# Wide-head attention stage: PSUM hand-over between the projection, value-product and output-product phases on the tensor engine

A Trainium2 kernel in raw Bass, reviewed for correctness before it was run.

## The reference

~~~python
import numpy as np
import jax
import jax.numpy as jnp
def _softmax(x, axis=-1):
    return jax.nn.softmax(x, axis=axis)
def _gelu(x):
    return jax.nn.gelu(x, approximate=True)
def _silu(x):
    return jax.nn.silu(x)
def _sigmoid(x):
    return jax.nn.sigmoid(x)
def _layernorm(x, axis=-1, eps=1e-05):
    m = jnp.mean(x, axis=axis, keepdims=True)
    v = jnp.var(x, axis=axis, keepdims=True)
    return (x - m) / jnp.sqrt(v + eps)
def _scatter_add(tgt, idx, src, axis=0):
    return tgt.at[idx].add(src)
def _segment_sum(src, seg, n):
    return jax.ops.segment_sum(src, seg, n)
kernel_name = 'mk_flamingo_gated_d2_seqx_r4_914268'
def setup_inputs(seed: int=0):
    np.random.seed(seed)
    _w = jnp.asarray
    def _rec_inputs():
        import jax
        import jax.numpy as jnp
        _rk = jax.random.key(seed)
        x = 0.0002417 + 0.9998 * jax.random.normal(jax.random.fold_in(_rk, 1), (8, 512, 256), jnp.float32)
        _lenS = 512 - jax.random.randint(jax.random.fold_in(_rk, 7), (8,), 0, max(1, 512 // 4) + 1, jnp.int32)
        _lenS2 = 1601 - jax.random.randint(jax.random.fold_in(_rk, 8), (8,), 0, max(1, 1601 // 4) + 1, jnp.int32)
        _ctx_1024P = jax.random.normal(jax.random.fold_in(_rk, 11), (8, 16, 256), jnp.float32)
        _ctx_1024c = jax.random.dirichlet(jax.random.fold_in(_rk, 511), 0.3 * jnp.ones((16,), jnp.float32), (8, 1601))
        _ctx_1024t = jnp.einsum('bsk,bkd->bsd', _ctx_1024c, _ctx_1024P)
        _ctx_1024t = _ctx_1024t * jax.lax.rsqrt(jnp.mean(jnp.square(_ctx_1024t)) + 1e-12) * 0.953939
        ctx_1024 = 7.22013e-05 + 1.00017 * (_ctx_1024t + 0.3 * jax.random.normal(jax.random.fold_in(_rk, 611), (8, 1601, 256), jnp.float32))
        _g = jax.random.normal(jax.random.fold_in(_rk, 9001), (2, 2), jnp.float32)
        _g = jnp.sign(_g) * jnp.maximum(jnp.abs(_g), 1.0) + (_g == 0) * 1.0
        g_xattn = _g[0]
        g_ffn = _g[1]
        return (x, ctx_1024, g_xattn, g_ffn)
    x, ctx_1024, g_xattn, g_ffn = _rec_inputs()
    def _L0_xattn_setup():
        import jax, jax.numpy as jnp
        import numpy as np
        EMBED_DIM = 256
        NUM_HEADS = 16
        HEAD_DIM = EMBED_DIM // NUM_HEADS
        key = jax.random.key(seed)
        ks = jax.random.split(key, 8)
        B, S, D = (4, 512, EMBED_DIM)
        scale = 1.0 / np.sqrt(D)
        return {'values': jax.random.normal(ks[0], (B, S, D), jnp.float32), 'keys': jax.random.normal(ks[1], (B, S, D), jnp.float32), 'query': jax.random.normal(ks[2], (B, S, D), jnp.float32), 'Wv': jax.random.normal(ks[3], (D, D), jnp.float32) * scale, 'Wk': jax.random.normal(ks[4], (D, D), jnp.float32) * scale, 'Wq': jax.random.normal(ks[5], (D, D), jnp.float32) * scale, 'Wo': jax.random.normal(ks[6], (D, D), jnp.float32) * scale, 'bo': jnp.zeros((D,), jnp.float32)}
    _L0_xattn_all = _L0_xattn_setup()
    _L0_xattn_in = {k: v for k, v in _L0_xattn_all.items() if k in ('Wv', 'Wk', 'Wq', 'Wo', 'bo')}
    del _L0_xattn_all
    def _L0_ffn_setup():
        import jax, jax.numpy as jnp
        import numpy as np
        NUM_EXPERTS = 4
        key = jax.random.key(seed)
        ks = jax.random.split(key, 8)
        B, L, H = (8, 512, 256)
        F = 4 * H
        s = 0.02
        x = jax.random.normal(ks[0], (B, L, H), dtype=jnp.float32)
        Wr = jax.random.normal(ks[1], (H, NUM_EXPERTS), dtype=jnp.float32) * s
        br = jnp.zeros((NUM_EXPERTS,), dtype=jnp.float32)
        We1 = jax.random.normal(ks[2], (NUM_EXPERTS, H, F), dtype=jnp.float32) * s
        be1 = jnp.zeros((NUM_EXPERTS, F), dtype=jnp.float32)
        We2 = jax.random.normal(ks[3], (NUM_EXPERTS, F, H), dtype=jnp.float32) * s
        be2 = jnp.zeros((NUM_EXPERTS, H), dtype=jnp.float32)
        return {'x': x, 'Wr': Wr, 'br': br, 'We1': We1, 'be1': be1, 'We2': We2, 'be2': be2}
    _L0_ffn_all = _L0_ffn_setup()
    _L0_ffn_in = {k: v for k, v in _L0_ffn_all.items() if k in ('Wr', 'br', 'We1', 'be1', 'We2', 'be2')}
    del _L0_ffn_all
    def _L1_xattn_setup():
        import jax, jax.numpy as jnp
        import numpy as np
        E = 256
        R = 16
        B = 4
        S = 512
        key = jax.random.key(seed)
        ks = jax.random.split(key, 12)
        inp = {'query': jax.random.normal(ks[0], (B, S, E), jnp.float32), 'key': jax.random.normal(ks[1], (B, S, E), jnp.float32), 'value': jax.random.normal(ks[2], (B, S, E), jnp.float32), 'Q_weight': jax.random.normal(ks[3], (E, E), jnp.float32) / np.sqrt(E), 'K_weight': jax.random.normal(ks[4], (E, E), jnp.float32) / np.sqrt(E), 'V_weight': jax.random.normal(ks[5], (E, E), jnp.float32) / np.sqrt(E), 'Q_A': 0.02 * jax.random.normal(ks[6], (R, E), jnp.float32), 'Q_B': 0.02 * jax.random.normal(ks[7], (E, R), jnp.float32), 'K_A': 0.02 * jax.random.normal(ks[8], (R, E), jnp.float32), 'K_B': 0.02 * jax.random.normal(ks[9], (E, R), jnp.float32), 'V_A': 0.02 * jax.random.normal(ks[10], (R, E), jnp.float32), 'V_B': 0.02 * jax.random.normal(ks[11], (E, R), jnp.float32), 'O_weight': jax.random.normal(jax.random.fold_in(key, 99), (E, E), jnp.float32) / np.sqrt(E)}
        return inp
    _L1_xattn_all = _L1_xattn_setup()
    _L1_xattn_in = {k: v for k, v in _L1_xattn_all.items() if k in ('Q_weight', 'K_weight', 'V_weight', 'Q_A', 'Q_B', 'K_A', 'K_B', 'V_A', 'V_B', 'O_weight')}
    del _L1_xattn_all
    def _L1_ffn_setup():
        import jax, jax.numpy as jnp
        import numpy as np
        TOPK = 8
        BN_EPS = 1e-05
        key = jax.random.key(seed)
        ks = jax.random.split(key, 5)
        b, n, d = (2, 256, 256)
        h, nk, kd = (8, 64, 128)
        ne = nk * nk
        scale = 0.02
        return {'inputs': jax.random.normal(ks[0], (b, n, d), jnp.float32), 'gamma': jnp.ones((d,), jnp.float32), 'beta': jnp.zeros((d,), jnp.float32), 'w_q': jax.random.normal(ks[1], (2 * h * kd, d), jnp.float32) * scale, 'keys': jax.random.normal(ks[2], (h, nk, 2, kd), jnp.float32) * scale, 'key_in': jax.random.normal(ks[3], (ne, d), jnp.float32) * scale, 'key_out': jax.random.normal(ks[4], (ne, d), jnp.float32) * scale}
    _L1_ffn_all = _L1_ffn_setup()
    _L1_ffn_in = {k: v for k, v in _L1_ffn_all.items() if k in ('gamma', 'beta', 'w_q', 'keys', 'key_in', 'key_out')}
    del _L1_ffn_all
    return {'x': x, 'ctx_1024': ctx_1024, 'g_xattn': g_xattn, 'g_ffn': g_ffn, 'L0_xattn_Wv': _L0_xattn_in['Wv'], 'L0_xattn_Wk': _L0_xattn_in['Wk'], 'L0_xattn_Wq': _L0_xattn_in['Wq'], 'L0_xattn_Wo': _L0_xattn_in['Wo'], 'L0_xattn_bo': _L0_xattn_in['bo'], 'L0_ffn_Wr': _L0_ffn_in['Wr'], 'L0_ffn_br': _L0_ffn_in['br'], 'L0_ffn_We1': _L0_ffn_in['We1'], 'L0_ffn_be1': _L0_ffn_in['be1'], 'L0_ffn_We2': _L0_ffn_in['We2'], 'L0_ffn_be2': _L0_ffn_in['be2'], 'L1_xattn_Q_weight': _L1_xattn_in['Q_weight'], 'L1_xattn_K_weight': _L1_xattn_in['K_weight'], 'L1_xattn_V_weight': _L1_xattn_in['V_weight'], 'L1_xattn_Q_A': _L1_xattn_in['Q_A'], 'L1_xattn_Q_B': _L1_xattn_in['Q_B'], 'L1_xattn_K_A': _L1_xattn_in['K_A'], 'L1_xattn_K_B': _L1_xattn_in['K_B'], 'L1_xattn_V_A': _L1_xattn_in['V_A'], 'L1_xattn_V_B': _L1_xattn_in['V_B'], 'L1_xattn_O_weight': _L1_xattn_in['O_weight'], 'L1_ffn_gamma': _L1_ffn_in['gamma'], 'L1_ffn_beta': _L1_ffn_in['beta'], 'L1_ffn_w_q': _L1_ffn_in['w_q'], 'L1_ffn_keys': _L1_ffn_in['keys'], 'L1_ffn_key_in': _L1_ffn_in['key_in'], 'L1_ffn_key_out': _L1_ffn_in['key_out']}
def reference(x, ctx_1024, g_xattn, g_ffn, L0_xattn_Wv, L0_xattn_Wk, L0_xattn_Wq, L0_xattn_Wo, L0_xattn_bo, L0_ffn_Wr, L0_ffn_br, L0_ffn_We1, L0_ffn_be1, L0_ffn_We2, L0_ffn_be2, L1_xattn_Q_weight, L1_xattn_K_weight, L1_xattn_V_weight, L1_xattn_Q_A, L1_xattn_Q_B, L1_xattn_K_A, L1_xattn_K_B, L1_xattn_V_A, L1_xattn_V_B, L1_xattn_O_weight, L1_ffn_gamma, L1_ffn_beta, L1_ffn_w_q, L1_ffn_keys, L1_ffn_key_in, L1_ffn_key_out):
    import jax
    import jax.numpy as jnp
    def _L0_xattn_ref(values, keys, query, Wv, Wk, Wq, Wo, bo):
        import jax, jax.numpy as jnp
        import numpy as np
        EMBED_DIM = 256
        NUM_HEADS = 16
        HEAD_DIM = EMBED_DIM // NUM_HEADS
        N = query.shape[0]
        H, Dh = (NUM_HEADS, HEAD_DIM)
        v = (values @ Wv.T).reshape(N, -1, H, Dh)
        k = (keys @ Wk.T).reshape(N, -1, H, Dh)
        q = (query @ Wq.T).reshape(N, -1, H, Dh)
        energy = jnp.einsum('nqhd,nkhd->nhqk', q, k)
        attn = jax.nn.softmax(energy / jnp.sqrt(jnp.float32(EMBED_DIM)), axis=3)
        out = jnp.einsum('nhql,nlhd->nqhd', attn, v).reshape(N, -1, H * Dh)
        return out @ Wo.T + bo
    def _L0_ffn_ref(x, Wr, br, We1, be1, We2, be2):
        import jax, jax.numpy as jnp
        import numpy as np
        NUM_EXPERTS = 4
        logits = jnp.einsum('blh,he->ble', x, Wr) + br
        top_expert = jnp.argmax(logits, axis=-1)
        mask = jax.nn.one_hot(top_expert, NUM_EXPERTS, dtype=x.dtype)
        out = jnp.zeros_like(x)
        for e in range(NUM_EXPERTS):
            h1 = jax.nn.relu(jnp.einsum('blh,hf->blf', x, We1[e]) + be1[e])
            oe = jnp.einsum('blf,fh->blh', h1, We2[e]) + be2[e]
            out = out + mask[..., e:e + 1] * oe
        return out
    def _L1_xattn_ref(query, key, value, Q_weight, K_weight, V_weight, Q_A, Q_B, K_A, K_B, V_A, V_B, O_weight):
        import jax, jax.numpy as jnp
        import numpy as np
        E = 256
        R = 16
        B = 4
        S = 512
        embed_dim = Q_weight.shape[0]
        Q = jnp.einsum('bse,fe->bsf', query, Q_weight) + jnp.einsum('bse,re->bsr', query, Q_A) @ Q_B.T
        K = jnp.einsum('bse,fe->bsf', key, K_weight) + jnp.einsum('bse,re->bsr', key, K_A) @ K_B.T
        V = jnp.einsum('bse,fe->bsf', value, V_weight) + jnp.einsum('bse,re->bsr', value, V_A) @ V_B.T
        scores = jnp.einsum('bqe,bke->bqk', Q, K) / jnp.sqrt(jnp.float32(embed_dim))
        attn = jax.nn.softmax(scores, axis=-1)
        out = jnp.einsum('bqk,bke->bqe', attn, V)
        return jnp.einsum('bse,fe->bsf', out, O_weight)
    def _L1_ffn_ref(inputs, gamma, beta, w_q, keys, key_in, key_out):
        import jax, jax.numpy as jnp
        import numpy as np
        TOPK = 8
        BN_EPS = 1e-05
        b, n, d = inputs.shape
        h, nk, _, kd = keys.shape
        k = TOPK
        x = inputs.reshape(b * n, d)
        mu = jnp.mean(x, axis=0)
        var = jnp.mean(jnp.square(x - mu), axis=0)
        xn = (x - mu) * jax.lax.rsqrt(var + BN_EPS) * gamma + beta
        q = (xn @ w_q.T).reshape(b, n, 2, h, kd).transpose(2, 0, 1, 3, 4)
        sim = jnp.einsum('pbnhd,hkpd->pbnhk', q, keys)
        s, i = jax.lax.top_k(sim, k)
        sx, sy = (s[0], s[1])
        ix, iy = (i[0], i[1])
        all_scores = (sx[..., :, None] + sy[..., None, :]).reshape(b, n, h, k * k)
        all_idx = (ix[..., :, None] * nk + iy[..., None, :]).reshape(b, n, h, k * k)
        scores, pk = jax.lax.top_k(all_scores, k)
        idx = jnp.take_along_axis(all_idx, pk, axis=-1)
        w_down = key_in[idx]
        w_up = key_out[idx]
        o = jnp.einsum('bnd,bnhkd->bnhk', inputs, w_down)
        o = jax.nn.gelu(o, approximate=False) * jax.nn.softmax(scores, axis=-1)
        return jnp.einsum('bnhk,bnhkd->bnd', o, w_up)
    x = x + jnp.tanh(g_xattn[0]) * _L0_xattn_ref(ctx_1024, ctx_1024, _layernorm(x, axis=-1), L0_xattn_Wv, L0_xattn_Wk, L0_xattn_Wq, L0_xattn_Wo, L0_xattn_bo)
    x = x + jnp.tanh(g_ffn[0]) * _L0_ffn_ref(_layernorm(x, axis=-1), L0_ffn_Wr, L0_ffn_br, L0_ffn_We1, L0_ffn_be1, L0_ffn_We2, L0_ffn_be2)
    x = x + jnp.tanh(g_xattn[1]) * _L1_xattn_ref(_layernorm(x, axis=-1), ctx_1024, ctx_1024, L1_xattn_Q_weight, L1_xattn_K_weight, L1_xattn_V_weight, L1_xattn_Q_A, L1_xattn_Q_B, L1_xattn_K_A, L1_xattn_K_B, L1_xattn_V_A, L1_xattn_V_B, L1_xattn_O_weight)
    x = x + jnp.tanh(g_ffn[1]) * _L1_ffn_ref(_layernorm(x, axis=-1), L1_ffn_gamma, L1_ffn_beta, L1_ffn_w_q, L1_ffn_keys, L1_ffn_key_in, L1_ffn_key_out)
    return x
_drawn_inputs = setup_inputs
def setup_inputs(seed=0):
    import zlib
    import numpy as np
    out = dict(_drawn_inputs(seed))
    spreads = {'g_ffn': (-1.0, 0.6),
     'L0_xattn_bo': (0.0, 0.1),
     'L0_ffn_br': (0.0, 0.1),
     'L0_ffn_be1': (0.0, 0.278),
     'L0_ffn_be2': (0.0, 0.1),
     'L1_ffn_gamma': (1.0, 0.6),
     'L1_ffn_beta': (0.0, 0.8)}
    factors = {'L1_xattn_Q_A': 8.0,
     'L1_xattn_Q_B': 8.0,
     'L1_xattn_K_A': 8.0,
     'L1_xattn_K_B': 8.0,
     'L1_xattn_V_A': 5.654,
     'L1_xattn_V_B': 5.213,
     'L1_ffn_w_q': 8.0,
     'L1_ffn_keys': 8.0,
     'L1_ffn_key_in': 8.0,
     'L1_ffn_key_out': 8.0}
    for name, (base, spread) in spreads.items():
        noise = np.random.default_rng([zlib.crc32(name.encode()), seed]).standard_normal(out[name].shape)
        drawn = base * np.exp(spread * noise) if base else spread * noise
        out[name] = jnp.asarray(drawn.astype(out[name].dtype))
    for name, factor in factors.items():
        out[name] = (out[name] * factor).astype(out[name].dtype)
    return out
~~~

## The kernel before

This version failed with a data race:

~~~text
PsumBankConflict: PSUM bank conflict (core 0): PE WRITE(aw_psw) and the earlier DVE READ(aw_psw) both use PSUM bank 6, partitions 0-31, and nothing orders them: the earlier instruction is DVE instruction #1988 and engine PE is only synchronized with DVE instructions through #1983. Two engines may not access one 2048-byte PSUM bank within the same 32-partition quadrant at the same time, reads included and whether or not their bytes overlap (here partitions 0-127 on DVE and 0-127 on PE): the bank is one single-ported RAM per partition and the hardware does not arbitrate. On trn2 the NEFF runs to completion and NRT reports TRAINIUM_NC_ERROR_TYPE_PSUM_COLLISION (NRT_EXEC_COMPLETED_WITH_ERR, code 1004), a colliding read can return corrupted data and a colliding Activation or DVE write is mostly dropped; measured for every pairing of a PE write, an Activation read or write and a DVE read or write in one block, clean across quadrants and across banks. Order the two with a semaphore wait, or put them on different banks. (neuron-cc's scheduler fences such pairs, in a pass concourse does not run; Tile serializes the accesses to each PSUM bank.)
[cut]
~~~

Parts that the change does not touch are left out, as marked.

~~~python
from contextlib import ExitStack
import concourse.bass as bass
from concourse import mybir
F32 = mybir.dt.float32
BF16 = mybir.dt.bfloat16
F16 = mybir.dt.float16
U32 = mybir.dt.uint32
I32 = mybir.dt.int32
ALU = mybir.AluOpType
ACT = mybir.ActivationFunctionType
AX = mybir.AxisListType
P = 128
B, S, D = 8, 512, 256
KEYS = 1601
KC = D // P
QT = S // P
NT = B * QT
KT = -(-KEYS // P)
H, DH = 16, 16
HG = 4
G = H // HG
LN_EPS = 1e-5
# ... lines 23 to 26 left out
KEY_SPANS = spans(KEYS, 512)
# ... lines 28 to 36 left out
class Stage:
# ... lines 38 to 43 left out
    def sb(self, name, shape, dt=F32):
        return self.ctx.enter_context(self.nc.sbuf_tensor(f"{self.name}_{name}", shape, dt))
    def ps(self, name, shape, dt=F32):
        return self.ctx.enter_context(self.nc.psum_tensor(f"{self.name}_{name}", shape, dt))
# ... lines 48 to 62 left out
def project(nc, sem, t):
    PB = 2
    chunks = [("k", m, a, n) for m in range(KC) for a, n in KEY_SPANS] + [("q", m, 0, S) for m in range(KC)]
    NCH, RING = len(chunks), 4
    NKC = KC * len(KEY_SPANS)
    with Stage(nc, "pj") as st:
# ... lines 69 to 85 left out
        NSTORE = 3 + 3 + 1
# ... lines 87 to 258 left out
Q_PART = [0, 1, 0, 1, 2, 0]
K_PART = [0, 0, 1, 1, 0, 2]
TERMS = DH * len(Q_PART)
STACK = TERMS + 3
MAX_PARTS = 4
MAX_ROWS = DH * MAX_PARTS
def attend_heads(nc, sem, t):
    SLOTS = G
    PRING, SBANKS, MBANKS = 8, 3, 2
    NST = KT * HG
    MSPAN = 512
    NFULL, REST = KEYS // MSPAN, KEYS % MSPAN
    NM = NFULL + 1
    max_jobs = [(p, q, c) for p in range(HG // 2) for q in range(QT) for c in range(NFULL)]
    max_jobs += [(p, None, NFULL) for p in range(HG // 2)]
    SCALE = 1.0 / float(D) ** 0.5
    UNITS = B * G
    NLOAD = 2 * len(Q_PART) + 2 * MAX_PARTS
    INVERT_IN, INVERT_AT = 3, (14, 16, 18)
    TURN_AT = 10
    BETWEEN = 2
    NJ = len(max_jobs)
    PER_STEP = NJ // KT
    assert NJ == PER_STEP * KT and QT * REST <= MSPAN
    EARLY = PER_STEP * (KT + 1 - TURN_AT)
    TURN_BEHIND = TURN_AT * HG
# ... lines 285 to 291 left out
    with Stage(nc, "at") as st:
# ... lines 293 to 339 left out
        with nc.Block() as block:
# ... lines 341 to 537 left out
            def _(dve):
# ... lines 539 to 571 left out
                OWN = 2
# ... lines 573 to 581 left out
            def _(pool):
# ... lines 583 to 624 left out
                PER_UNIT = -(-len(blocks) // (UNITS - 4))
# ... lines 626 to 645 left out
E = 4
F = 4 * D
FC = F // P
TOK = 256
TQ = TOK // P
FULL_BLOCKS = B * S // TOK
MAX_BLOCKS = FULL_BLOCKS + E - 1
REGION = B * S + TOK
def route(nc, sem, t, st):
    NO, NX = 4, 4
# ... lines 656 to 863 left out
def experts(nc, sem, t):
    with Stage(nc, "ex") as stage:
# ... lines 866 to 872 left out
        HB = 4
# ... lines 874 to 908 left out
                                                      t["ident"][:, :])
                    ins.then_inc(turned, 1)
                turn(0)
                for e in range(E):
                    with pe.Fori(first[e], first[e + 1]) as n:
                        def up_product(c):
                            pe.wait_ge(relud, n * FC + c + 1)
                            for k in range(KC):
                                ins = nc.tensor.matmul(ps_h[:, c % HB, 0:TOK], w1[:, e, k, c * P:c * P + P], xsT[:, k, :],
                                                       start=k == 0, stop=k == KC - 1)
                            ins.then_inc(up, 1)
                        def down_product(c):
                            pe.wait_ge(relud, n * FC + c + 1 + HB)
                            for q in range(TQ):
                                ins = nc.tensor.matmul(ps_o[:, q, 0:D], hid[:, c, q * P:q * P + P], w2[:, e, c, :],
                                                       start=c == 0, stop=c == FC - 1)
                            ins.then_inc(down, 1)
                        pe.wait_ge(xsT_ready, n + 2)
                        for c in range(FC + 2):
                            if c < FC:
                                up_product(c)
                            if c == FC // 2:
                                turn(n + 1)
                            if c == 2:
                                pe.wait_ge(y_ready, n + 1)
                            if c >= 2:
                                down_product(c - 2)
            @block.scalar
            def _(act):
                act.sem_inc(relud, HB)
                act.sem_inc(down, 1)
                act.wait_ge(w_in, 16 * (2 * E + 2))
                first = starts(act)
                for e in range(E):
                    with act.Fori(first[e], first[e + 1]) as n:
                        act.wait_ge(down, n * FC + 1)
                        for c in range(FC):
                            act.wait_ge(up, n * FC + c + 1)
                            nc.scalar.activation(hid[:, c, :], ps_h[:, c % HB, 0:TOK], ACT.Relu,
                                                 bias=b1[:, e * FC + c:e * FC + c + 1]).then_inc(relud, 1)
                        act.wait_ge(y_ready, n + 2)
                        act.dma_start(t["ys_dram"][bass.ds(n, 1)].rearrange("a (k p) d -> p (a k) d", p=P),
                                      y[:, :, :]).then_inc(y_stored, 16)
                act.wait_ge(y_stored, first[E] * 16 + 1)
                gate(act, t["act_gate"])
            @block.vector
            def _(dve):
                dve.sem_inc(xsT_ready, 1)
                dve.sem_inc(y_ready, 1)
                dve.sem_inc(y_stored, 1)
                dve.wait_ge(w_in, 16 * (2 * E + 2))
                first = starts(dve)
                dve.wait_ge(turned, 2)
                nc.vector.tensor_copy(xsT[:, :, :], ps_t[:, :, :]).then_inc(xsT_ready, 1)
                for e in range(E):
                    with dve.Fori(first[e], first[e + 1]) as n:
                        dve.wait_ge(turned, n + 3)
                        dve.wait_ge(up, n * FC + FC)
                        nc.vector.tensor_copy(xsT[:, :, :], ps_t[:, :, :]).then_inc(xsT_ready, 1)
                        dve.wait_ge(down, n * FC + FC + 1)
                        dve.wait_ge(y_stored, n * 16 + 1)
                        nc.vector.tensor_tensor(y[:, :, :], ps_o[:, :, 0:D],
                                                b2[:, e, :].unsqueeze(1).broadcast_to([P, TQ, D]), ALU.add).then_inc(y_ready, 1)
def attend_wide(nc, sem, t):
    SCALE = 1.0 / float(D) ** 0.5
    RING = 4
    NORMS_AT, OUT_AT, MIX_AT, LAST_AT = 4, 1, 7, 9
    ROWS_AT, TOTAL_AT = (4, 9), 6
    order = [("next", 0), ("next", 1)]
    for b in range(B):
        order += [("next", b + 2)] * (b + 2 < B) + [("last", b - 2)] * (b >= 2)
    order += [("last", B - 2), ("last", B - 1)]
    nth = {job: n + 1 for n, job in enumerate(order)}
    with Stage(nc, "aw") as st:
        ctxT, ctx = t["wide_ctxT"], (t["wide_ctx"], st.sb("ctx1", [P, KT, D]))
        amat, cmat = t["amat"], t["cmat"]
        xn, xnT, gT = st.sb("xn", [P, QT, D]), st.sb("xnT", [P, KC, S]), st.sb("gT", [P, 2, KC, S])
        sT, uT = st.sb("sT", [P, 2, KT, S]), st.sb("uT", [P, KC, S])
        top, total, rows = st.sb("top", [P, S]), st.sb("total", [P, S]), st.sb("rows", [P, QT, P])
        ones, peak, fac = st.sb("ones", [P, P]), st.sb("peak", [P, QT]), st.sb("fac", [P, QT])
        stats, mv = st.sb("stats", [P, QT, 6]), st.sb("mv", [P, QT, 2])
        ve, sd, rstd = st.sb("ve", [P, QT]), st.sb("sd", [P, QT]), st.sb("rstd", [P, QT])
        y = st.sb("y", [P, QT, D])
        xl, xlT = st.sb("xl", [P, QT, D]), t["heads0"]
        ps_s, ps_p, ps_w = st.ps("pss", [P, RING, 512]), st.ps("psp", [P, 2, 4, P]), st.ps("psw", [P, KC, 512])
        y_in, y_used = sem("aw_y"), sem("aw_y_used")
        ctxT_in, ctx_in = t["wide_ctxT_in"], t["wide_ctx_in"]
        own, normed, var, sdr = sem("aw_own"), sem("aw_normed"), sem("aw_var"), sem("aw_sd")
        s_mm, s_out, s_max = sem("aw_s_mm"), sem("aw_s_out"), sem("aw_s_max")
        peaks_mm, peaked, shifted, expd, summed = (sem(f"aw_{n}") for n in ("peaks_mm", "peaked", "shifted", "exp", "summed"))
        n_turned, xnT_out, a_mm, gT_out = (sem(f"aw_{n}") for n in ("n_turned", "xnT_out", "a_mm", "gT_out"))
        u_mm, uT_out, o_mm, o_out = (sem(f"aw_{n}") for n in ("u_mm", "uT_out", "o_mm", "o_out"))
        l_turned, l_out, l_counted, l_stored = (sem(f"aw_last_{n}") for n in ("turned", "out", "counted", "stored"))
        def slot(b, kt):
            return (b * (KT + 1) + kt) % RING
        def turned_max(b):
            return 2 + 3 * (b - 1) + 1 if b else 1
        def max_rows(b):
            return turned_max(b) + 1
        def sums_mm(b):
            return 2 + 3 * (b + 1) if b < B - 1 else 2 + 3 * (B - 1) + 1
        u_at = [ps_w[:, :, :]] * (B - 1) + [ps_s[:, 0:KC, :]]
        with nc.Block() as block:
            @block.sync
            def _(sp):
                def rows_in(b):
                    sp.wait_ge(ctx_in, 32 * b)
                    sp.dma_start(ctx[b % 2][:, 0:KT - 1, :], t["ctx_in"][b, 0:(KT - 1) * P].rearrange("(k p) d -> p k d", p=P))\
                        .then_inc(ctx_in, 16)
                    sp.dma_start(ctx[b % 2][0:key_rows(KT - 1), KT - 1, :], t["ctx_in"][b, (KT - 1) * P:KEYS]).then_inc(ctx_in, 16)
                def last_out(b):
                    sp.wait_ge(l_out, b + 1)
                    sp.dma_start(t["x_dram"][bass.ds(b * QT, QT)].rearrange("q p d -> p q d"),
                                 t["x"][:, bass.ds(b * QT, QT), :]).then_inc(l_stored, 16)
                    for k in range(KC):
                        sp.dma_start(t["xT_dram"][bass.ds(b * QT, QT), :, k, :].rearrange("q p n -> p q n"),
                                     xlT[:, k, :].rearrange("p (q n) -> p q n", n=P)).then_inc(l_stored, 16)
                sp.sem_inc(l_stored, 1)
                rows_in(1)
                for b in range(B):
                    if b >= 3:
                        last_out(b - 3)
                    if b + 2 < B:
                        sp.wait_ge(s_mm, (b + 1) * KT)
                        wide_turned_in(sp, t, b + 2, b % 2)
                    if 1 <= b < B - 1:
                        sp.wait_ge(u_mm, b)
                        rows_in(b + 1)
                for b in range(B - 3, B):
                    last_out(b)
                sp.wait_ge(l_stored, 16 * (1 + KC) * B + 1)
            @block.tensor
            def _(pe):
                def turn_norms(b):
                    pe.wait_ge(normed, nth["next", b] * QT)
                    for k in range(KC):
                        for q in range(QT):
                            ins = nc.tensor.transpose(ps_p[:, k, q, :], xn[:, q, k * P:k * P + P], t["ident"][:, :])
                    ins.then_inc(n_turned, 1)
                def turn_last(b):
                    pe.wait_ge(normed, nth["last", b] * QT)
                    for k in range(KC):
                        for q in range(QT):
                            ins = nc.tensor.transpose(ps_p[:, k, q, :], xl[:, q, k * P:k * P + P], t["ident"][:, :])
                    ins.then_inc(l_turned, 1)
                def a_product(b):
                    pe.wait_ge(xnT_out, b + 1)
                    if b >= 3:
                        pe.wait_ge(o_out, b - 2)
                    for m in range(KC):
                        for k in range(KC):
                            ins = nc.tensor.matmul(ps_w[:, m, :], amat[:, k, m * P:m * P + P], xnT[:, k, :],
                                                   start=k == 0, stop=k == KC - 1)
                    ins.then_inc(a_mm, 1)
                def score_tile(b, kt):
                    r = key_rows(kt)
                    if kt >= RING:
                        pe.wait_ge(s_out, b * KT + kt - RING + 1)
                    elif kt == RING - 1:
                        pe.wait_ge(shifted, b * KT)
                    elif b:
                        pe.wait_ge(s_out, b * KT)
                    for k in range(KC):
                        ins = nc.tensor.matmul(ps_s[0:r, slot(b, kt), :], ctxT[:, b % 2, k, kt * P:kt * P + r], gT[:, b % 2, k, :],
                                               start=k == 0, stop=k == KC - 1)
                    ins.then_inc(s_mm, 1)
                def turn_top(b):
                    pe.wait_ge(s_max, (b + 1) * (KT - 1))
                    pe.wait_ge(xnT_out, min(b + 2, B))
                    if b >= 3:
                        pe.wait_ge(l_out, b - 2)
                    for q in range(QT):
                        ins = nc.tensor.transpose(ps_p[:, 0, q, :], top[:, q * P:q * P + P], t["ident"][:, :])
                    ins.then_inc(peaks_mm, 1)
                def spread_rows(b):
                    pe.wait_ge(peaked, b + 1)
                    pe.wait_ge(s_out, b * KT + KT - RING + 1)
                    nc.tensor.matmul(ps_s[:, slot(b, KT), :], ones[:, :], rows[:, :, :].rearrange("p q n -> p (q n)"),
                                     start=True, stop=True).then_inc(peaks_mm, 1)
                def sums(b):
                    pe.wait_ge(summed, (b + 1) * (KT - 1))
                    for q in range(QT):
                        ins = nc.tensor.matmul(ps_p[:, 1, 0, q:q + 1], total[:, q * P:q * P + P], ones[:, 0:1], start=True, stop=True)
                    ins.then_inc(peaks_mm, 1)
                def u_tile(b, m, kt):
                    r = key_rows(kt)
                    if m == 0:
                        pe.wait_ge(expd, b * KT + kt + 1)
                    return nc.tensor.matmul(u_at[b][:, m, :], ctx[b % 2][0:r, kt, m * P:m * P + P], sT[0:r, b % 2, kt, :],
                                            start=kt == 0, stop=kt == KT - 1)
                def out_product(b):
                    pe.wait_ge(uT_out, b + 1)
                    for q in range(QT):
                        for k in range(KC):
                            ins = nc.tensor.matmul(ps_w[:, q // 2, (q % 2) * D:(q % 2) * D + D], uT[:, k, q * P:q * P + P],
                                                   cmat[:, k, :], start=k == 0, stop=k == KC - 1)
                    ins.then_inc(o_mm, 1)
                def u_ready(b):
                    pe.wait_ge(ctx_in, 32 * (b + 1))
                    pe.wait_ge(gT_out, min(b + 3, B))
                turn_norms(0)
                a_product(0)
                for b in range(B):
                    pe.wait_ge(gT_out, b + 1)
                    pe.wait_ge(ctxT_in[b % 2], (b // 2) * 16 + 16)
                    for kt in range(KT):
                        score_tile(b, kt)
                        if kt == OUT_AT and b >= 2:
                            out_product(b - 2)
                        if kt == NORMS_AT and b + 1 < B:
                            turn_norms(b + 1)
                        if kt == MIX_AT and b + 1 < B:
                            a_product(b + 1)
                        if kt == LAST_AT and b >= 3:
                            pe.wait_ge(xnT_out, min(b + 2, B))
                            turn_last(b - 3)
                    if b == 0:
                        turn_top(0)
                        spread_rows(0)
                        continue
                    u_ready(b - 1)
                    for kt in range(KT):
                        u_tile(b - 1, 0, kt)
                        if kt == ROWS_AT[0]:
                            turn_top(b)
                        elif kt == ROWS_AT[1]:
                            spread_rows(b)
                    for kt in range(KT):
                        ins = u_tile(b - 1, 1, kt)
                        if kt == TOTAL_AT:
                            sums(b - 1)
                    ins.then_inc(u_mm, 1)
                u_ready(B - 1)
                pe.wait_ge(s_out, B * KT)
                pe.wait_ge(shifted, B * KT)
                for m in range(KC):
                    for kt in range(KT):
                        ins = u_tile(B - 1, m, kt)
                        if m == 0 and kt == ROWS_AT[0]:
                            out_product(B - 2)
                            pe.wait_ge(peaked, B)
                            turn_last(B - 3)
                        elif m == 1 and kt == ROWS_AT[1]:
                            pe.wait_ge(l_out, B - 2)
                            sums(B - 1)
                ins.then_inc(u_mm, 1)
                pe.wait_ge(normed, nth["last", B - 2] * QT)
                turn_last(B - 2)
                pe.wait_ge(o_out, B - 1)
                out_product(B - 1)
                pe.wait_ge(l_out, B - 1)
                turn_last(B - 1)
            @block.scalar
            def _(act):
                def root(n):
                    act.wait_ge(var, n)
                    nc.scalar.activation(sd[:, :], ve[:, :], ACT.Sqrt).then_inc(sdr, 1)
                def copy(dst, src, ready, n, done):
                    act.wait_ge(ready, n)
                    nc.scalar.activation(dst, src, ACT.Copy).then_inc(done, 1)
                def norms_out(b):
                    copy(xnT[:, :, :].rearrange("p k (q n) -> p k q n", n=P), ps_p[:, :, :, :], n_turned, b + 1, xnT_out)
                def last_out(b):
                    act.wait_ge(l_stored, b * 16 * (1 + KC) + 1)
                    act.wait_ge(l_counted, b + 1)
                    copy(xlT.rearrange("p k (q n) -> p k q n", n=P), ps_p[:, :, :, :], l_turned, b + 1, l_out)
                root(1)
                norms_out(0)
                copy(gT[:, 0, :, :], ps_w[:, :, :], a_mm, 1, gT_out)
                root(2)
                for b in range(B):
                    s = b % 2
                    if b >= 2:
                        act.wait_ge(u_mm, b - 1)
                        act.wait_ge(summed, (b - 1) * (KT - 1))
                    for kt in range(KT):
                        r = key_rows(kt)
                        act.wait_ge(s_mm, b * KT + kt + 1)
                        nc.scalar.activation(sT[0:r, s, kt, :], ps_s[0:r, slot(b, kt), :], ACT.Copy).then_inc(s_out, 1)
                        if kt == NORMS_AT + 1 and b + 1 < B:
                            norms_out(b + 1)
                        if kt == MIX_AT + 1 and b + 1 < B:
                            copy(gT[:, 1 - s, :, :], ps_w[:, :, :], a_mm, b + 2, gT_out)
                        if kt == LAST_AT + 1 and b >= 3:
                            last_out(b - 3)
                    for kt in range(KT):
                        r = key_rows(kt)
                        act.wait_ge(shifted, b * KT + kt + 1)
                        nc.scalar.activation(sT[0:r, s, kt, :], sT[0:r, s, kt, :], ACT.Exp, scale=SCALE).then_inc(expd, 1)
                    if b + 2 < B:
                        root(nth["next", b + 2])
                    if b >= 2:
                        root(nth["last", b - 2])
                    if b:
                        copy(uT[:, :, :], u_at[b - 1], u_mm, b, uT_out)
                last_out(B - 3)
                root(nth["last", B - 2])
                act.wait_ge(o_mm, B - 1)
                copy(uT[:, :, :], u_at[B - 1], u_mm, B, uT_out)
                last_out(B - 2)
                root(nth["last", B - 1])
                last_out(B - 1)
            @block.vector
            def _(dve):
                me = Own(dve, own)
                def norms(b):
                    dve.wait_ge(y_in, b * 16 * QT + 16 * QT)
                    tiles = t["x"][:, bass.ds(b * QT, QT), :]
                    me.then(nc.vector.scalar_tensor_tensor(tiles, y[:, :, :], t["gate_f"](0), tiles, ALU.mult, ALU.add))
                    dve.sem_inc(y_used, 1)
                    if b:
                        dve.wait_ge(n_turned, b)
                    norm_tiles(nc, dve, me, lambda q: t["x_tile"](b * QT + q), lambda q: xn[:, q, :],
                               stats, mv, ve, rstd, t["dve_gate"], var, (sdr, nth["next", b]), sd, normed)
                def last_norms(b):
                    if b:
                        dve.wait_ge(l_turned, b)
                    norm_tiles(nc, dve, me, lambda q: t["x_tile"](b * QT + q), lambda q: xl[:, q, :],
                               stats, mv, ve, rstd, t["dve_gate"], var, (sdr, nth["last", b]), sd, normed)
                def last_stats(b):
                    dve.wait_ge(l_out, b + 1)
                    gate(dve, t["dve_gate"])
                    for k in range(KC):
                        ins = nc.vector.bn_stats(t["bstats"][:, k, bass.ds(b, 1), :].rearrange("p a c -> p (a c)"), xlT[:, k, :])
                    ins.then_inc(l_counted, 1)
                def add_out(b):
                    dve.wait_ge(o_mm, b + 1)
                    for q in range(QT):
                        ins = nc.vector.scalar_tensor_tensor(t["x_tile"](b * QT + q),
                                                             ps_w[:, q // 2, (q % 2) * D:(q % 2) * D + D],
                                                             fac[:, q:q + 1], t["x_tile"](b * QT + q), ALU.mult, ALU.add)
                    ins.then_inc(o_out, 1)
                    dve.wait_ge(o_out, b + 1)
                def keep_max(b, kt):
                    r = key_rows(kt)
                    dve.wait_ge(s_out, b * KT + kt + 1)
                    if kt == 1:
                        before = sT[0:r, b % 2, 0, :]
                    else:
                        dve.wait_ge(s_max, b * (KT - 1) + kt - 1)
                        before = top[0:r, :]
                    nc.vector.tensor_tensor(top[0:r, :], before, sT[0:r, b % 2, kt, :], ALU.max).then_inc(s_max, 1)
                def find_peaks(b):
                    dve.wait_ge(peaks_mm, turned_max(b))
                    me.then(nc.vector.tensor_reduce(peak[:, :], ps_p[:, 0, :, :], AX.X, ALU.max))
                    nc.vector.tensor_tensor(rows[:, :, :], t["ident"][:, :].unsqueeze(1).broadcast_to([P, QT, P]),
                                            peak[:, :].unsqueeze(2).broadcast_to([P, QT, P]), ALU.mult).then_inc(peaked, 1)
                def shift(b, kt):
                    r = key_rows(kt)
                    nc.vector.tensor_tensor(sT[0:r, b % 2, kt, :], sT[0:r, b % 2, kt, :], ps_s[0:r, slot(b, KT), :],
                                            ALU.subtract).then_inc(shifted, 1)
                def invert(b):
                    dve.wait_ge(peaks_mm, sums_mm(b))
                    me.then(nc.vector.reciprocal(fac[:, :], ps_p[:, 1, 0, 0:QT]))
                    me.then(nc.vector.tensor_scalar(fac[:, :], fac[:, :], t["gate_x"](1), None, ALU.mult))
                me.then(nc.vector.memset(ones[:, :], 1.0))
                dve.sem_inc(y_used, 1)
                dve.sem_inc(l_counted, 1)
                norms(0)
                norms(1)
                for b in range(B):
                    for kt in range(1, KT):
                        keep_max(b, kt)
                        if kt == OUT_AT + 2 and b >= 2:
                            add_out(b - 2)
                    if b >= 3:
                        last_stats(b - 3)
                    find_peaks(b)
                    dve.wait_ge(peaks_mm, max_rows(b))
                    for kt in range(KT):
                        shift(b, kt)
                    if b:
                        invert(b - 1)
                    if b + 2 < B:
                        norms(b + 2)
                    if b >= 2:
                        last_norms(b - 2)
                last_stats(B - 3)
                add_out(B - 2)
                last_norms(B - 2)
                invert(B - 1)
                last_stats(B - 2)
                add_out(B - 1)
                last_norms(B - 1)
                last_stats(B - 1)
            @block.gpsimd
            def _(pool):
                def rows_from(b):
                    pool.wait_ge(y_used, b + 1)
                    for q in range(QT):
                        nc.gpsimd.indirect_dma_start(
                            out=y[:, q, :], out_offset=None, in_=t["ys_rows"],
                            in_offset=bass.IndirectOffsetOnAxis(ap=t["slots"][:, b * QT + q:b * QT + q + 1], axis=0)).then_inc(y_in, 16)
                def add_probs(b, kt):
                    r = key_rows(kt)
                    pool.wait_ge(expd, b * KT + kt + 1)
                    if kt == 1:
                        if b:
                            pool.wait_ge(peaks_mm, sums_mm(b - 1))
                        before = sT[0:r, b % 2, 0, :]
                    else:
# ... lines 1310 to 1319 left out
MH, NK, KD = 8, 64, 128
TOP = 8
SEL = MH * TOP
YH = NK // 2
HT = P // 2
def memory(nc, sem, t, out):
    TB = 16
    NB = HT // TB
    CRING = 2
    YB = 4
    ND = YH // YB
    WP = 2
    MB = 4
    RUN = 4
    NHOT = WP + MB
    QN = 2 + WP
    UP = 2.0 ** 15
    with Stage(nc, "mt") as st:
# ... lines 1338 to 1373 left out
        NSEL = 16
# ... lines 1375 to 1692 left out
def build(nc, ins, out, debug=None):
    with ExitStack() as ctx:
        def sem(name):
            return ctx.enter_context(nc.semaphore(name))
        bstats = ctx.enter_context(nc.sbuf_tensor("bstats_sb", [P, KC, B, 6], F32))
        x_life, stage_life = ctx.enter_context(ExitStack()), ctx.enter_context(ExitStack())
        ident = ctx.enter_context(nc.sbuf_tensor("ident_sb", [P, P], F32))
        gates = ctx.enter_context(nc.sbuf_tensor("gates_sb", [P, 4], F32))
        opened = ctx.enter_context(nc.sbuf_tensor("opened_sb", [P, 4], F32))
        mk = ctx.enter_context(nc.sbuf_tensor("mk", [P, KC, 2 * MH * NK], F32))
        gamma = ctx.enter_context(nc.sbuf_tensor("gamma", [P, KC], F32))
        beta = ctx.enter_context(nc.sbuf_tensor("beta", [P, KC], F32))
        amat = x_life.enter_context(nc.sbuf_tensor("amat", [P, KC, D], F32))
        cmat = x_life.enter_context(nc.sbuf_tensor("cmat", [P, KC, D], F32))
        x = x_life.enter_context(nc.sbuf_tensor("x_rows", [P, NT, D], F32))
        slots = x_life.enter_context(nc.sbuf_tensor("slots_sb", [P, NT], U32))
        keys = x_life.enter_context(nc.sbuf_tensor("keys", [P, 2 * MH, NK], F32))
        low = x_life.enter_context(nc.sbuf_tensor("low", [P, 2, D], F32))
        route_sb = {n: x_life.enter_context(nc.sbuf_tensor("early_" + n, shape, F32)) for n, shape in
                    (("wr", [P, KC, E]), ("br", [P, E]), ("iota_e", [P, E]), ("base0", [P, E]), ("before", [P, P]))}
        ring = stage_life.enter_context(nc.sbuf_tensor("ring", [P, 8, S], F32))
        quad = stage_life.enter_context(nc.sbuf_tensor("quad", [P, 4, S], F32))
        xs_dram = nc.dram_tensor("xs_dram", (E, REGION, D), F32, kind="Internal").ap()
        ys_dram = nc.dram_tensor("ys_dram", (MAX_BLOCKS, TOK, D), F32, kind="Internal").ap()
        t = {
# ... lines 1718 to 1729 left out
            "x_dram": nc.dram_tensor("x_dram", (NT, P, D), F32, kind="Internal").ap(),
            "xT_dram": nc.dram_tensor("xT_dram", (NT, P, KC, P), F32, kind="Internal").ap(),
# ... lines 1732 to 1739 left out
            "k_dram": nc.dram_tensor("k_dram", (B, 3, D, KEYS), BF16, kind="Internal").ap(),
            "q_dram": nc.dram_tensor("q_dram", (B, 3, D, S), BF16, kind="Internal").ap(),
            "v_dram": nc.dram_tensor("v_dram", (B, G, P, KT * HG * DH), F32, kind="Internal").ap(),
            "xs_dram": xs_dram, "xs_rows": xs_dram.rearrange("e n d -> (e n) d"), "slots": slots,
            "ys_dram": ys_dram, "ys_rows": ys_dram.rearrange("e n d -> (e n) d"),
            "o_dram": nc.dram_tensor("o_dram", (B, D, S), F32, kind="Internal").ap(),
# ... lines 1746 to 1759 left out
        t["wide_ctxT"] = wide_life.enter_context(nc.sbuf_tensor("wide_ctxT", [P, 2, KC, KEYS], F32))
        t["wide_ctx"] = wide_life.enter_context(nc.sbuf_tensor("wide_ctx", [P, KT, D], F32))
# ... lines 1762 to 1812 left out
def kernel(**inputs):
# ... lines 1814 to 1818 left out
    ins = {n: nc.dram_tensor(n, a.shape, mybir.dt.from_np(a.dtype), kind="ExternalInput").ap() for n, a in arrays.items()}
    out = nc.dram_tensor("out", (B, S, D), F32, kind="ExternalOutput").ap()
# ... lines 1821 to 1824 left out
~~~

## The change

The `attend_wide` stage pipelines eight batches and shares the two `ps_w` banks among the query mix, the value product and the output product. The change makes `u_ready(b)` also wait on `o_out`. The tensor engine then starts a value product in `ps_w` only after the vector engine has added the earlier output product to `x`. The first batch has no earlier output product, and the last batch's value product goes to `ps_s`, so both are exempt.

~~~diff
--- before.py
+++ after.py
@@ -1105,8 +1105,10 @@
                     ins.then_inc(o_mm, 1)
                 def u_ready(b):
                     pe.wait_ge(ctx_in, 32 * (b + 1))
                     pe.wait_ge(gT_out, min(b + 3, B))
+                    if 1 <= b < B - 1:
+                        pe.wait_ge(o_out, b)
                 turn_norms(0)
                 a_product(0)
                 for b in range(B):
                     pe.wait_ge(gT_out, b + 1)
~~~

## The check

The check is the build for the chip, then a run in the instruction-level simulator with its race detector on. The run must end, and the outputs must be finite and agree with the reference within bounds. The ways it can end:

A. it passes
B. a data race: two accesses to the same memory (SBUF, PSUM or DRAM) that nothing orders, a PSUM bank conflict among them
C. a semaphore race: a wait that different increments can meet, or an increment or clear that is not ordered with a wait and can change what the wait sees
D. deadlock or hang: instructions wait on each other for ever, whether the build finds the cycle, the simulator stops, or the run times out
E. NaN or inf turns up in an output or on the way
F. wrong values: finite, but they differ from the reference by more than the check allows
G. a read of memory that was never written or still holds another tile's data, or an access out of bounds
H. the build refuses the kernel: no space, an operand or instruction that the hardware rules do not allow, or a check of the builder such as low-precision accumulation
I. the chip stops the program with an error

## The review, before the run

**PSUM map.** `ps_s` holds banks 0-3, `ps_p` banks 4-5 and `ps_w` banks 6-7. This agrees with the reported bank 6. KT is 13.

**The reported conflict.** In trip b=7 PE issues `out_product(5)`, and DVE reads it in `add_out(5)` after `keep_max(7, 3)`. For b<=6 the following `a_product(b + 1)` waits `o_out >= b - 1`, but trip 7 has no `a_product`. So `u_tile(6, ...)` overwrote `ps_w` unordered. The message fits: three `keep_max` instructions and two bank-6 reads after #1983 give #1988.

**The new wait.** `u_ready(6)` now waits `o_out >= 6`, which is `add_out(0..5)`, so this conflict is closed. For b=1..5 the wait repeats what `a_product` already required. Batch 7 writes `ps_s`, so its exemption is right.

**Deadlock.** `add_out(5)` needs `o_mm >= 6`, and PE issued `out_product(5)` after score tile 1 of the same trip. It also needs `s_out` for tile 3, whose score tile PE issues before `u_ready(6)`. `o_out` has only DVE increments. No cycle.

**Other `ps_w` hand-overs.**
- `out_product(b)` waits `uT_out >= b + 1`, so ACT has read the value product.
- `u_ready` waits `gT_out >= min(b + 3, B)`, so ACT has read the mix.
- The tail has `pe.wait_ge(o_out, B - 1)` before `out_product(B - 1)`. Safe.

**`ps_s`.** Score tiles wait for `s_out` four tiles back. Tile 3 waits `shifted >= b * KT` for the spread maximum. The last value product waits for both totals of 104. Safe.

**`peaks_mm`.** There are two increments in trip 0 and three in each of trips 1..7, making 23, and `sums(7)` makes 24. `sums_mm(7)` is 24. Safe.

**`normed`.** The DVE call order matches `order`: last 5, 6 and 7 are numbers 14, 15 and 16. Safe as a count.

**`ps_p`, bank 5.** `sums(b)` writes `ps_p[:, 1, 0, q:q + 1]` and `invert(b)` reads it on DVE. Both turns later rewrite all of bank 5, so each must follow the previous `invert`. In the loop this rests on DVE program order. `invert(b - 1)` precedes `norms(b + 2)` and `last_norms(b - 2)`, and the next turn waits on their `normed` count. `turn_last(4)` in trip 7 is covered by `last_norms(4)` after `invert(5)`. `turn_last(5)` is covered by `last_norms(5)` after `invert(6)`.

**The tail reverses that order.** DVE runs `last_norms(B - 2)` and then `invert(B - 1)`. PE runs `sums(B - 1)` at m=1, kt=9, three more `u_tile` matmuls, `pe.wait_ge(normed, nth["last", B - 2] * QT)`, and `turn_last(B - 2)`.

That wait is `normed >= 60`, which `last_norms(6)` meets before `invert(7)` starts. The wait inside `turn_last` is the same one. PE takes no other wait between `sums(7)` and `turn_last(6)`. `invert(7)` signals only `own`, which PE never waits on.

In the other direction, `invert(7)` waits `peaks_mm >= 24`, which only orders it after `sums(7)`. So the transposes into `ps_p[:, 1, q, :]` and the reciprocal's read of `ps_p[:, 1, 0, 0:QT]` are unordered. They share bank 5 on all partitions, and the q=0 bytes overlap.

The Trainium skill's PSUM page says two engines on one bank and quadrant at once collide without arbitration. The old report shows the detector judges by synchronisation. The former failure came earlier in the run and could have hidden this pair. If PE also wins in time, `fac` for batch 7 comes from transposed activations.

**Remaining tail.** `sums(7)` follows `last_out(5)` through `l_out >= 6`. The `uT` copy for batch 7 waits `o_mm >= 7`. `xlT` is guarded by `l_stored` and `l_counted`. `turn_last(7)` waits for `last_norms(7)`, which follows `invert(7)`. Shapes, dtypes and numerics are unchanged.

Least trusted place: `turn_last(B - 2)` against `invert(B - 1)`.

A 6%, B 87%, C 1%, D 2%, E 1%, F 2%, G 0.5%, H 0.3%, I 0.2%.

Forecast: B

## The result

The version failed with a data race.

~~~text
PsumBankConflict: PSUM bank conflict (core 0): DVE READ(aw_psp) and the earlier PE WRITE(aw_psp) both use PSUM bank 5, partitions 0-31, and nothing orders them: the earlier instruction is PE instruction #7430 and engine DVE is only synchronized with PE instructions through #7419. Two engines may not access one 2048-byte PSUM bank within the same 32-partition quadrant at the same time, reads included and whether or not their bytes overlap (here partitions 0-127 on PE and 0-127 on DVE): the bank is one single-ported RAM per partition and the hardware does not arbitrate. On trn2 the NEFF runs to completion and NRT reports TRAINIUM_NC_ERROR_TYPE_PSUM_COLLISION (NRT_EXEC_COMPLETED_WITH_ERR, code 1004), a colliding read can return corrupted data and a colliding Activation or DVE write is mostly dropped; measured for every pairing of a PE write, an Activation read or write and a DVE read or write in one block, clean across quadrants and across banks. Order the two with a semaphore wait, or put them on different banks. (neuron-cc's scheduler fences such pairs, in a pass concourse does not run; Tile serializes the accesses to each PSUM bank.)
Prior Instruction I-23041 :  PE Matmult out=[dt.float32@aw_psp_set+896:[[1024, 128], [1, 128]]] in=[dt.float32@ident_sb_set:[[128, 128], [1, 128]], dt.float32@aw_xl_set+896:[[1024, 128], [1, 128]]] start_tensor_calc=True stop_tensor_calc=True is_transpose=True tile_size=(128, 128) tile_position=(0, 0)  update:S[aw_last_turned]++1
Current Instruction I-24482 : DVE Reciprocal wait:S[aw_peaks_mm]>=24 out=[dt.float32@aw_fac_set:[[4, 128], [1, 4]]] in=[dt.float32@aw_psp_set+512:[[1024, 128], [1, 4]]]  update:S[aw_own]++1
~~~

## The repair

A later version passed the same check. Against the failing version:

~~~diff
--- before.py
+++ after.py
@@ -1144,19 +1144,19 @@
                 pe.wait_ge(s_out, B * KT)
                 pe.wait_ge(shifted, B * KT)
                 for m in range(KC):
                     for kt in range(KT):
                         ins = u_tile(B - 1, m, kt)
                         if m == 0 and kt == ROWS_AT[0]:
                             out_product(B - 2)
                             pe.wait_ge(peaked, B)
                             turn_last(B - 3)
-                        elif m == 1 and kt == ROWS_AT[1]:
+                        elif m == 1 and kt == ROWS_AT[0]:
                             pe.wait_ge(l_out, B - 2)
                             sums(B - 1)
                 ins.then_inc(u_mm, 1)
                 pe.wait_ge(normed, nth["last", B - 2] * QT)
                 turn_last(B - 2)
                 pe.wait_ge(o_out, B - 1)
                 out_product(B - 1)
                 pe.wait_ge(l_out, B - 1)
                 turn_last(B - 1)
@@ -1281,20 +1281,20 @@
                         shift(b, kt)
                     if b:
                         invert(b - 1)
                     if b + 2 < B:
                         norms(b + 2)
                     if b >= 2:
                         last_norms(b - 2)
                 last_stats(B - 3)
                 add_out(B - 2)
+                invert(B - 1)
                 last_norms(B - 2)
-                invert(B - 1)
                 last_stats(B - 2)
                 add_out(B - 1)
                 last_norms(B - 1)
                 last_stats(B - 1)
             @block.gpsimd
             def _(pool):
                 def rows_from(b):
                     pool.wait_ge(y_used, b + 1)
                     for q in range(QT):
~~~

## Which parts matter

Each of these was run through the same check:

- only the part of the repair at lines 1153 to 1153 (from `elif m == 1 and kt == ROWS_AT[1]:`) of the failing version: failed with a data race ("PsumBankConflict: PSUM bank conflict (core 0): PE WRITE(aw_psp) and the earlier DVE READ(aw_psp) both use PSUM bank 5, partitions 0-31, and nothing orders them: the earlier instruction is DVE instruction #2053 and engine PE is only synchronized with DVE instructions through #2052. Two engines may not access one 2048-byte PSUM bank within the same 32-partition quadrant at the same time, reads included and whether or not their bytes overlap (here partitions 0-127 on DVE and 0-127 on PE): the bank is one single-ported RAM per partition and the hardware does")
- only the part of the repair at lines 1290 to 1291 (from `last_norms(B - 2)`) of the failing version: passed the check

## Why

The fault lies in the last pass of `attend_wide`, in lines the change did not touch. `sums(B - 1)` writes the batch-7 totals to `ps_p[:, 1, 0, q:q + 1]`, which is PSUM bank 5. `invert(B - 1)` reads them on DVE with `nc.vector.reciprocal(fac[:, :], ps_p[:, 1, 0, 0:QT])`. `turn_last(B - 2)` then rewrites `ps_p` from PE, bank 5 included.

The only gate between the totals and that rewrite is `pe.wait_ge(normed, nth["last", B - 2] * QT)`, which is `normed >= 60`. In the failing version DVE runs `last_norms(B - 2)` first and `invert(B - 1)` after it. All sixty `normed` increments therefore belong to instructions ahead of the reciprocal in DVE's order, and none of them depends on it. The reciprocal itself increments only `own`, which PE never waits on. The reciprocal's wait, `peaks_mm >= 24`, orders it after `sums(B - 1)` and after nothing later on PE.

The message fits by count. KT is 13 and `sums(B - 1)` runs at m=1, kt=9, so three `u_tile` matmuls (kt 10, 11, 12) and eight transposes of `turn_last(B - 2)` follow it. DVE is synchronised through #7419, taken as the last matmul of the totals, and 7419 + 3 + 8 = 7430. The printed prior instruction writes `aw_psp_set+896`, which is k=1, q=3. It reads `aw_xl_set+896` and increments `aw_last_turned`, so it is the last of those eight. The reciprocal reads `aw_psp_set+512`, bytes that the k=1, q=0 transpose had already overwritten in PE order.

The `o_out` wait added in `u_ready` concerns `ps_w`, banks 6 and 7. The earlier report on `aw_psw` did not come back, and the `aw_psp` report took its place. The earlier message named DVE #1988. The partial repair's run numbers the DVE side of this pair #2053, so the bank 6 conflict lay earlier in the DVE stream and was reported first.

Of the repair, the swap that puts `invert(B - 1)` before `last_norms(B - 2)` is the cure, and alone it passed the check. With it, the wait for `normed >= 60` can only be met after DVE has gone past the reciprocal. That is the order the loop already uses, where `invert(b - 1)` comes before `norms(b + 2)` and `last_norms(b - 2)`. It is a real ordering, not a way to quiet the detector. `add_out(B - 2)` still comes before the new `fac` is written, and `add_out(B - 1)` after.

Moving the sums from `ROWS_AT[1]` to `ROWS_AT[0]` does not cure the fault. Alone it failed on the same bank with the sides exchanged: DVE #2053 read first, and the PE write was synchronised only through DVE #2052. That fits the reciprocal following directly after the last `normed` increment. The move changes which side arrives first and adds no order. With the swap, it probably lets DVE wait less for the totals; its effect on time is not run.

The runs do not show what values the failing version would have written, since the check stopped at the race. The bodies of `Own` and `norm_tiles` are left out above, so the exact instruction that makes the last `normed` increment is inferred.

## On a chip

Yes, if the two overlap or PE goes first: the Trainium skill's page "PSUM — Partial Sum Buffer" says a PE write against a VectorE read of one bank and quadrant raises a collision error and mostly corrupts the read, and the tool message reports the same error and says that the read can return corrupted data. From the code, the bytes overlap too, so when the transposes win outright the batch-7 `fac` is computed from transposed activations with no collision at all. How often a chip would meet either order is not run.

## The review in hindsight

The review was right on the letter and on the pair of accesses. The deciding step was to take the bank 5 rule it had found in the loop, that each turn must follow the previous `invert` through DVE program order and `normed`, and to test it again on the tail. There it saw that "The tail reverses that order" and that `normed >= 60` is met before `invert(7)` starts.

It also checked the opposite direction, and found that `peaks_mm >= 24` reaches only as far as `sums(7)`. Its count of "three more `u_tile` matmuls" before the transposes agrees with the distance from #7419 to #7430 in the report.

It did not commit to which side would come first. The two runs that failed on bank 5, the failing version and the partial repair, show one order each, so that caution was sound. No real flaw shows.

## What to carry to other kernels

When a buffer's reuse is guarded only by one engine's program order and a semaphore raised after the read, check that order again in the prologue and the tail, where calls are written out by hand and may be swapped. When a change fixes a reported PSUM conflict, trace every other bank of the stage as well, since a report may name one pair while a later one stays unseen, as here. Moving a producer earlier may only exchange which side of a race comes first; the wait that guards the overwrite must be one that can be met only after the last read has completed.
